# A change to a kernel

A Trainium2 kernel in Tile. Each change is traced through the code before it is run; then its result is given, and at the end why.

## The inputs

From the reference program:

~~~python
kernel_name = 'mk_recurrent_d2_jaxref_r8_8e7c6c'
~~~

The reference program's inputs, by name, type and shape:

~~~text
L0_attn_x: float32 [1, 2048, 128]
L0_attn_Wq: float32 [128, 128]
L0_attn_bq: float32 [128]
L0_attn_Wk: float32 [128, 128]
L0_attn_bk: float32 [128]
L0_attn_Wv: float32 [128, 128]
L0_attn_bv: float32 [128]
L0_ffn_Wqkv: float32 [384, 128]
L0_ffn_bqkv: float32 [384]
L0_ffn_Wo: float32 [128, 128]
L0_ffn_bo: float32 [128]
L0_ffn_g1: float32 [128]
L0_ffn_be1: float32 [128]
L0_ffn_g2: float32 [128]
L0_ffn_be2: float32 [128]
L0_ffn_Wg: float32 [8, 128]
L0_ffn_W1: float32 [8, 128, 512]
L0_ffn_b1: float32 [8, 512]
L0_ffn_W2: float32 [8, 512, 128]
L0_ffn_b2: float32 [8, 128]
L1_attn_W_qkv: float32 [128, 384]
L1_attn_W_out: float32 [128, 128]
L1_ffn_g1: float32 [128]
L1_ffn_g2: float32 [128]
L1_ffn_Wq: float32 [128, 128]
L1_ffn_Wkc: float32 [32, 128]
L1_ffn_Wvc: float32 [32, 128]
L1_ffn_Wo: float32 [128, 128]
L1_ffn_Wr: float32 [8, 128]
L1_ffn_expert_bias: float32 [8]
L1_ffn_sW1: float32 [128, 128]
L1_ffn_sW2: float32 [128, 128]
L1_ffn_sW3: float32 [128, 128]
L1_ffn_eW1: float32 [8, 128, 128]
L1_ffn_eW2: float32 [8, 128, 128]
L1_ffn_eW3: float32 [8, 128, 128]
~~~

## The kernel

This version passes the check below. Parts that the changes do not touch are left out, as marked.

~~~python
import math
from contextlib import ExitStack
import numpy as np
import concourse.bass as bass
import concourse.tile as tile
from concourse import mybir
from concourse.masks import make_identity
from concourse._compat import with_exitstack
F32 = mybir.dt.float32
F32R = mybir.dt.float32r
I32 = mybir.dt.int32
U8 = mybir.dt.uint8
AF = mybir.ActivationFunctionType
ALU = mybir.AluOpType
AX = mybir.AxisListType
PSUM = bass.MemoryType.PSUM
P = 128
T = 2048
NT = T // P
G = 4
NG = NT // G
GW = G * P
E = 8
FC = 4
H0 = 4
DK = P // H0
H1 = 16
HD = P // H1
CS = 64
NC = T // CS
GC = GW // CS
KR = 3 * DK + 2
NS = NT + E - 1
# ... lines 34 to 37 left out
PACKS = {
    "gate0": [("wv", P), ("woT", P), ("wgT", E), ("bv", 1), ("g1", 1), ("be1", 1)],
    "attn0": [("wqT", P), ("wkT", P), ("wvT", P), ("bq", 1), ("bk", 1)],
    "layer1": [
        ("wqkv", 3 * P), ("wout", P), ("wqT", P), ("wkcT", 3 * DK), ("wvcT", DK), ("woT", P),
        ("wrT", E), ("eb", E), ("g1", 1), ("g2", 1),
    ],
}
ROWS = [("bo", P), ("g1", P), ("be1", P), ("g2", P), ("be2", P), ("bv", P)]
@with_exitstack
def two_layers(ctx: ExitStack, tc: tile.TileContext, a: dict, out: bass.AP):
    nc = tc.nc
    consts = ctx.enter_context(tc.tile_pool(name="consts", bufs=1))
    weights = ctx.enter_context(tc.tile_pool(name="weights", bufs=1))
# ... lines 52 to 66 stand in the diff
        eng.dma_start(t, a[name])
        lo = 0
        out = {}
        for part, w in parts:
            out[part] = t[:, lo : lo + w]
            lo += w
        return out
# ... lines 74 to 80 stand in the diff
        rows[name] = rows_t[:, lo : lo + w]
        lo += w
    load_x(2)
    wa0 = pack("attn0", nc.scalar, l0)
    load_x(3)
    ident = consts.tile([P, P], F32, tag="ident", name="ident")
    make_identity(nc, ident)
    causal = consts.tile([P, P], F32, tag="causal", name="causal")
    nc.gpsimd.memset(causal, 0.0)
    nc.gpsimd.affine_select(
        out=causal, in_=causal, compare_op=ALU.is_ge, fill=NEG, base=0,
        pattern=[[-1, P]], channel_multiplier=1,
# ... lines 93 to 95 left out
    nc.gpsimd.affine_select(
        out=before_t, in_=before_t, compare_op=ALU.is_gt, fill=0.0, base=0,
        pattern=[[1, P]], channel_multiplier=-1,
# ... lines 99 to 106 left out
    nc.gpsimd.iota(part_i, pattern=[[0, 1]], base=0, channel_multiplier=1)
# ... lines 108 to 110 left out
    nc.gpsimd.iota(first_i, pattern=[[P, NS]], base=0, channel_multiplier=0)
# ... lines 112 to 124 left out
    def rsqrt(ve, name):
# ... lines 126 to 128 left out
        r = small.tile(shape, F32, tag="rs_r", name=f"r_{name}", bufs=6)
        nc.vector.tensor_scalar(
            r.bitcast(I32), ve.bitcast(I32), -0.5, float(0x5F3759DF), ALU.mult, ALU.add
        )
        nc.vector.tensor_scalar(vh, ve, -0.5, None, ALU.mult)
        for _ in range(3):
            nc.vector.tensor_tensor(t, r, r, ALU.mult)
            nc.vector.tensor_tensor(t, t, vh, ALU.mult)
            nc.vector.scalar_tensor_tensor(r, t, 1.5, r, ALU.add, ALU.mult)
# ... lines 138 to 157 stand in the diff
    def spread(row, shape=(P, G, P)):
        return row.unsqueeze(1).to_broadcast(list(shape))
    def first_of_largest(v, pool, name, nt=NT):
        mx = pool.tile([P, nt], F32, tag=f"fl_mx{nt}", name=f"flm_{name}", bufs=2)
        oh = pool.tile([P, nt, E], F32, tag=f"fl_oh{nt}", name=f"flo_{name}", bufs=2)
        cm = pool.tile([P, nt], F32, tag=f"fl_cm{nt}", name=f"flc_{name}", bufs=2)
        whole = [P, nt, E]
        nc.vector.tensor_reduce(mx, v, AX.X, ALU.max)
        nc.vector.tensor_tensor(oh, v, mx.unsqueeze(2).to_broadcast(whole), ALU.is_equal)
        nc.vector.tensor_tensor(oh, oh, rev.unsqueeze(1).to_broadcast(whole), ALU.mult)
        nc.vector.tensor_reduce(cm, oh, AX.X, ALU.max)
        nc.vector.tensor_tensor(oh, oh, cm.unsqueeze(2).to_broadcast(whole), ALU.is_equal)
        return mx, oh
    def gate_stream(z, s, g, th):
        sl = slice(g * G, (g + 1) * G)
        nc.scalar.activation(th, z[:, sl, :], AF.Tanh, scale=0.5)
        nc.vector.scalar_tensor_tensor(th, th, 1.0, z[:, sl, :], ALU.add, ALU.mult)
        nc.vector.scalar_tensor_tensor(th, th, 0.5, s[:, sl, :], ALU.mult, ALU.mult)
# ... lines 176 to 211 stand in the diff
            nc.tensor.matmul(
                ps[:, j, :], lhsT=xnT[:, n * P : (n + 1) * P], rhs=wf, start=False, stop=True
            )
        r, mr = factors(ps, range(G), 1e-5, f"y0_{g}")
        for j in range(G):
            nc.scalar.activation(
                y[:, g * G + j, :P], ps[:, j, :], AF.Identity,
                bias=mr[:, j : j + 1], scale=r[:, j : j + 1],
            )
    def f_lg(g):
        cols = slice(g * GW, (g + 1) * GW)
# ... lines 223 to 229 stand in the diff
                ps[:, j * E : (j + 1) * E], lhsT=yT[:, n * P : (n + 1) * P], rhs=wg0["wgT"],
                start=True, stop=True,
            )
        nc.vector.tensor_copy(
            lg[:, g * G : (g + 1) * G, :], ps[:, : G * E].rearrange("p (j e) -> p j e", j=G)
# ... lines 235 to 247 stand in the diff
                ps[:, j, :], lhsT=xnT[:, n * P : (n + 1) * P], rhs=wa0["wvT"],
# ... lines 249 to 271 stand in the diff
    cum = l0.tile([P, E * NT + 1], F32, tag="cum", name="cum")
    nc.gpsimd.memset(cum[:, 0:1], 0.0)
    nc.vector.tensor_tensor_scan(
        cum[:, 1:], ones_t, count[:, :P], 0.0, ALU.mult, ALU.add
    )
    lo_e = cum[:, 0 : E * NT].rearrange("p (e n) -> p e n", e=E)[:, :, 0]
    hi_e = cum[:, 1:].rearrange("p (e n) -> p e n", e=E)[:, :, NT - 1]
    room = small.tile([P, E], F32, tag="room", name="room")
# ... lines 280 to 288 left out
    whole = [P, NT, E]
# ... lines 290 to 317 left out
    owned = small.tile([P, NS], F32, tag="owned", name="owned")
    nc.vector.tensor_reduce(owned, owner, AX.X, ALU.add)
    nc.vector.tensor_scalar(owned, owned, float(E - 1), float(P), ALU.min, ALU.mult)
    wrow = l0.tile([P, NS], I32, tag="wrow", name="wrow")
    nc.vector.tensor_scalar(wrow, owned, part_f, None, ALU.add)
    def causal_scores(n):
        width = (n + 1) * P
# ... lines 325 to 334 stand in the diff
                nc.vector.tensor_tensor(d, d, causal, ALU.add)
            nc.vector.tensor_reduce(
                mx[:, i : i + 1], s[:, : hi - lo], AX.X, ALU.max, negate=len(parts) == 1
            )
            held.append((lo, hi, s))
        neg = mx[:, 0:1]
        if len(parts) > 1:
            neg = small.tile([P, 1], F32, tag="neg", name=f"neg{n}")
            nc.vector.tensor_reduce(neg, mx[:, : len(parts)], AX.X, ALU.max, negate=True)
        for lo, hi, s in held:
            nc.scalar.activation(pr[:, lo:hi], s[:, : hi - lo], AF.Exp, bias=neg)
# ... lines 346 to 360 stand in the diff
        turned = turn(0)
        for i, ks in enumerate(blocks):
            pt = turned
            if i + 1 < len(blocks):
                turned = turn(i + 1)
            yield
            for j, k in enumerate(ks):
                nc.tensor.matmul(
                    po[:, : P + 1], lhsT=pt[:, j * P : (j + 1) * P], rhs=val[:, k, :],
                    start=k == 0, stop=k == nk - 1,
                )
        rec = small.tile([P, 1], F32, tag="rec", name=f"rec{n}")
        nc.vector.reciprocal(rec, po[:, P : P + 1])
        nc.vector.scalar_tensor_tensor(
            s0[:, n, :], po[:, :P], rec, rows["bv"], ALU.mult, ALU.add
        )
# ... lines 377 to 390 stand in the diff
                break
    wts, xts, ids, hts = {}, {}, {}, {}
    def expert_weights(t):
        w = l0.tile([P, WROW], F32, tag="wt", name=f"wt{t}", bufs=WAHEAD + 1)
# ... lines 395 to 399 left out
    def expert_rows(t):
        k = min(G, NS - t)
        xr = l0.tile([P, G, P + 1], F32, tag="xr", name=f"xr{t}", bufs=3)
        nc.sync.dma_start(
            xr[:, :k, :],
            sorted_in[t * P : (t + k) * P, :].rearrange("(n p) d -> p n d", p=P),
# ... lines 406 to 412 stand in the diff
        nc.vector.tensor_scalar(
            xt[:, : k * P], tp[:, : k * P], wg0["g1"], wg0["be1"], ALU.mult, ALU.add
        )
        for j in range(k):
            xts[t + j] = xt[:, j * P : (j + 1) * P]
# ... lines 418 to 424 stand in the diff
                ps[:, f * P : (f + 1) * P], lhsT=w[:, f * P : (f + 1) * P], rhs=xts[t],
                start=True, stop=True,
# ... lines 427 to 433 left out
                    ht[:, f, :], ps[:, f * P : (f + 1) * P], bias, 0.0, ALU.add, ALU.max
                )
# ... lines 436 to 442 stand in the diff
                start=f == 0, stop=f == FC - 1,
            )
        o = l0.tile([P, P], F32, tag="eo", name=f"eos{t}", bufs=4)
        nc.vector.tensor_tensor(o, ps[:, :P], w[:, 2 * FC * P + FC :], ALU.add)
        apart(
            nc.gpsimd.indirect_dma_start(
                out=moe_d[:, :], out_offset=bass.IndirectOffsetOnAxis(ap=ids.pop(t), axis=0),
# ... lines 450 to 453 left out
    ca = causal_rows()
# ... lines 455 to 458 left out
    for t in range(NS + 1):
        if t < NS:
            if t % G == 0:
                expert_turn(t, *rowsx)
                if t + G < NS:
                    rowsx = expert_rows(t + G)
            if t + WAHEAD < NS:
                expert_weights(t + WAHEAD)
            expert_first(t)
        if t >= 1:
# ... lines 469 to 476 stand in the diff
        nc.vector.tensor_tensor(y2[:, sl, :], y2[:, sl, :], spread(rows["be1"]), ALU.add)
    for g in range(NG):
        nc.sync.dma_start(
            moe[:, g * G : (g + 1) * G, :],
            moe_d[g * GW : (g + 1) * GW, :].rearrange("(n p) d -> p n d", p=P),
        )
    def z_group(g):
        sl = slice(g * G, (g + 1) * G)
        nc.gpsimd.tensor_tensor(moe[:, sl, :], moe[:, sl, :], y2[:, sl, :], ALU.add)
        tiles = list(range(g * G, (g + 1) * G))
        r, mr = factors(moe, tiles, 1e-5, f"z0_{g}")
        for i, n in enumerate(tiles):
            scale_shift(moe[:, n, :], moe[:, n, :], r[:, i : i + 1], mr[:, i : i + 1])
        yield
# ... lines 491 to 521 stand in the diff
            nc.tensor.transpose(tp[:, j * P : (j + 1) * P], src[:, j, :], ident)
        if scale is not None:
            nc.vector.tensor_scalar(dst, tp, scale, None, ALU.mult)
        else:
            evac(i, dst, tp)
    def onto_tokens(ps, lhs, w, width):
        for j in range(G):
            nc.tensor.matmul(
                ps[:, j * width : (j + 1) * width], lhsT=lhs[:, j * P : (j + 1) * P], rhs=w,
                start=True, stop=True,
# ... lines 532 to 569 stand in the diff
        mr = small.tile([P, 2, G], F32, tag="mr8", name=f"mr_x1_{g}")
        nc.vector.scalar_tensor_tensor(
            mr, mv[:, :, 0].unsqueeze(1).to_broadcast([P, 2, G]), -1.0,
            r.rearrange("p (i j) -> p i j", i=2), ALU.mult, ALU.mult,
        )
        nx = row(f"nx_{g}").rearrange("p (j d) -> p j d", j=G)
        for j in range(G):
            nc.gpsimd.tensor_scalar(
                nx[:, j, :], xs[:, g * G + j, :], r[:, G + j : G + j + 1], mr[:, 1, j : j + 1],
                ALU.mult, ALU.add,
            )
        for j in range(G):
            nc.gpsimd.tensor_scalar(
# ... lines 583 to 603 stand in the diff
        (hmask, [[-HD, H1]], 1, HD),
        (sel1, [[1, GW]], -CS, CS),
    ):
        nc.gpsimd.memset(m, 1.0)
        nc.gpsimd.affine_select(
            out=m, in_=m, compare_op=ALU.is_ge, fill=0.0, base=0,
            pattern=pattern, channel_multiplier=cm,
        )
        nc.gpsimd.affine_select(
            out=m, in_=m, compare_op=ALU.is_ge, fill=0.0, base=w - 1,
            pattern=[[-pattern[0][0], pattern[0][1]]], channel_multiplier=-cm,
        )
    late_f = a1.tile([P, CS], F32, tag="late_f", name="late_f")
    late = a1.tile([P, CS], U8, tag="late", name="late")
    nc.gpsimd.memset(late_f, 1.0)
    for c in range(2):
        v = late_f[c * CS : (c + 1) * CS, :]
        nc.gpsimd.affine_select(
            out=v, in_=v, compare_op=ALU.is_gt, fill=0.0, base=0,
            pattern=[[1, CS]], channel_multiplier=-1,
        )
    nc.vector.tensor_copy(late, late_f)
    masked = a1.tile([P, 1], F32, tag="masked", name="masked")
    nc.gpsimd.memset(masked, -65000.0)
    vbs = []
    for b in range(2):
        vb = a1.tile([P, GC, H1 // 2, 2, HD + 1], F32, tag=f"vb{b}", name=f"vb{b}")
        nc.gpsimd.memset(vb, 0.0)
        for i in range(2):
            nc.gpsimd.memset(vb[i * CS : (i + 1) * CS, :, :, i, HD : HD + 1], 1.0)
        vbs.append(vb)
    cumk = a1.tile([P, NC + 1], F32, tag="cumk", name="cumk")
    cumv = a1.tile([P, NC + 1], F32, tag="cumv", name="cumv")
    nc.vector.memset(cumk[:, 0:1], 0.0)
    nc.vector.memset(cumv[:, 0:1], 0.0)
# ... lines 639 to 644 stand in the diff
        nc.tensor.matmul(ps, lhsT=wqkv1[:, 0:P], rhs=xnT[g], start=True, stop=True)
        nc.scalar.mul(qT, ps, HD**-0.5)
        yield
        ps = bank(f"k1_{g}")
        nc.tensor.matmul(ps, lhsT=wqkv1[:, P : 2 * P], rhs=xnT[g], start=True, stop=True)
        nc.scalar.copy(kT, ps)
        xsum = small.tile([P, GC], F32, tag="xsum", name=f"xsum{g}", bufs=2)
        nc.vector.tensor_reduce(xsum, xnT[g].rearrange("p (c k) -> p c k", k=CS), AX.X, ALU.add)
        yield
        ps = bank(f"m1_{g}")
# ... lines 655 to 668 left out
        ck = a1.tile([P, GC, H1], F32, tag="ckm", name=f"ckm{g}", bufs=2)
# ... lines 670 to 675 left out
        for b in range(2):
            ps = ps_ck.tile([P, G, H1 // 2, 2, HD], F32, tag="ck", name=f"vv_{g}_{b}")
# ... lines 678 to 684 left out
            for i in range(2):
                half = slice(i * CS, (i + 1) * CS)
                nc.scalar.copy(vb[half, b * G : (b + 1) * G, :, i, 0:HD], ps[half, :, :, i, :])
            yield
        tp = bank(f"tp_cv{g}")
        nc.tensor.transpose(tp[:GC, :P], cumv[:, c0 : c0 + GC], ident)
        cv = a1.tile([GC, P], F32, tag="cv", name=f"cv{g}", bufs=2)
        nc.vector.tensor_scalar(cv, tp[:GC, :P], 0.5, None, ALU.mult)
        yield
        return qT, kT, vb, ck, cv
    def chunk_scores(n, have):
        qT, kT = have[0], have[1]
        prs = []
        for b in range(2):
            s = ps_ck.tile(whole, F32, tag="ck", name=f"ls{n}_{b}")
            for i in range(2):
                c = (2 * n + i) % GC
                kx = a1.tile(whole, F32, tag="kx", name=f"kx{n}_{b}_{i}", bufs=4)
                nc.gpsimd.tensor_tensor(
                    kx, kT[:, c * CS : (c + 1) * CS].unsqueeze(1).to_broadcast(whole),
                    hmask[:, b * 8 : (b + 1) * 8].unsqueeze(2).to_broadcast(whole), ALU.mult,
                )
                nc.tensor.matmul(
                    s[i * CS : (i + 1) * CS], lhsT=qT[:, c * CS : (c + 1) * CS], rhs=kx,
                    start=True, stop=True,
                )
            nc.vector.copy_predicated(
                s, late.unsqueeze(1).to_broadcast(whole), masked.unsqueeze(2).to_broadcast(whole)
            )
            mx = small.tile([P, H1 // 2], F32, tag="lmx", name=f"lmx{n}_{b}")
            nc.vector.tensor_reduce(mx, s, AX.X, ALU.max, negate=True)
            pr = a1.tile(whole, F32, tag="lp", name=f"lp{n}_{b}", bufs=4)
            for h in range(H1 // 2):
                nc.scalar.activation(pr[:, h, :], s[:, h, :], AF.Exp, bias=mx[:, h : h + 1])
            prs.append(pr)
            yield
        return prs
    def chunk_close(n, prs, have):
        qT, _, vb, ck, cv = have
        pts = []
        for b in range(2):
            tp = ps_ck.tile([P, G, P], F32, tag="ck", name=f"ltp{n}_{b}")
            for j in range(G):
                nc.tensor.transpose(tp[:, j, :], prs[b][:, 2 * j : 2 * j + 2, :], ident)
            pt = a1.tile([P, G, P], F32, tag="lpt", name=f"lpt{n}_{b}", bufs=3)
# ... lines 730 to 733 left out
        po = bank(f"lo{n}")
        for i in range(2):
            c = (2 * n + i) % GC
            half = slice(i * CS, (i + 1) * CS)
# ... lines 738 to 769 left out
    def chunk_out(g):
        tiles = slice(g * G, (g + 1) * G)
# ... lines 772 to 776 left out
    def chunked():
        before = None
        for g in range(NG):
            have = yield from chunk_group(g)
            for n in range(g * G, (g + 1) * G):
                prs = yield from chunk_scores(n, have)
                if before is not None:
                    yield from chunk_close(*before)
                    if before[0] % G == G - 1:
                        yield from chunk_out(before[0] // G)
                before = (n, prs, have)
        yield from chunk_close(*before)
# ... lines 789 to 804 stand in the diff
        neg = neg.rearrange("p h j -> p (h j)")
        nc.vector.tensor_copy(nhl[:, 0, :], neg)
        nc.vector.tensor_tensor(nhl[:, 1, :], neg, nhl[:, 0, :].bitcast(F32), ALU.subtract)
        yield
        tp = bank(f"tp_n{b}")
        rows = 2 * H0 * G
        nc.tensor.transpose(
            tp[:rows, :P], nhl.rearrange("p i r -> p (i r)").bitcast(F32), ident
        )
# ... lines 814 to 820 stand in the diff
    exs, boths, accs, sums, raw, oTs = {}, {}, {}, {}, {}, {}
    def scores_of(i, h):
        b, k = steps[i]
        if h % 2 == 0:
# ... lines 825 to 831 stand in the diff
        b, k = steps[i]
        if k == 0:
# ... lines 834 to 840 stand in the diff
            raw[b] = row(f"oT2_{b}")
            nc.vector.tensor_copy(raw[b], accs.pop(b))
        if k % 2 == 1:
            boths[i] = []
            for h in range(2):
                both = f1.tile([P, 2, GW], F32, tag="both", name=f"both{b}_{k}_{h}", bufs=3)
                nc.gpsimd.tensor_tensor(both, exs.pop((i - 1, h)), exs.pop((i, h)), ALU.add)
                boths[i].append(both)
# ... lines 849 to 886 left out
    def route(g):
        sl = slice(g * G, (g + 1) * G)
        ps = onto_tokens(bank(f"ao2_{g}"), oTs.pop(g), f1_woT, P)
        nc.vector.tensor_tensor(xn[:, sl, :], ps, xn[:, sl, :], ALU.add)
        yield
        mv = moments(xn, list(range(g * G, (g + 1) * G)), f"r2_{g}")
        ms = small.tile([P, G], F32, tag="ms", name=f"ms_r2_{g}")
        nc.vector.tensor_tensor(ms, mv[:, :, 0], mv[:, :, 0], ALU.mult)
        nc.vector.tensor_tensor(ms, ms, mv[:, :, 1], ALU.add)
        nc.vector.tensor_scalar(ms, ms, 1e-6, None, ALU.add)
        r = rsqrt(ms, f"r2_{g}")
        nx = row(f"nx2_{g}").rearrange("p (j d) -> p j d", j=G)
        for j in range(G):
            nc.vector.tensor_scalar(
# ... lines 901 to 907 stand in the diff
        lg = small.tile([P, G, E], F32, tag="lg1", name=f"lg1s_{g}")
        nc.vector.tensor_tensor(lg, ps, spread(wl1["eb"], (P, G, E)), ALU.add)
        yield
        comb = first_two(g, lg)
        yield
        tp = bank(f"tp_c{g}")
# ... lines 914 to 982 stand in the diff
            if k == 0 and b + 1 < NG:
                pk = peaks(b + 1)
            for h in range(H0):
                scores_of(i, h)
                if h == 1 or h == 3:
                    turns(pk, 2 + (k % 4 == 0))
                    turns(ck, 1)
        if 0 <= i - 1 < len(steps):
# ... lines 991 to 999 stand in the diff
    f1 = {k[7:]: v for k, v in d.items() if k.startswith("L1_ffn_")}
    a0 = {k[8:]: v for k, v in d.items() if k.startswith("L0_attn_")}
    parts = {
        "gate0": {
            "wv": f0["Wqkv"][2 * P : 3 * P], "woT": f0["Wo"].T, "wgT": f0["Wg"].T,
            "bv": col(f0["bqkv"][2 * P : 3 * P]), "g1": col(f0["g1"]), "be1": col(f0["be1"]),
# ... lines 1006 to 1021 left out
    rows = {
# ... lines 1023 to 1062 left out
~~~

## The check

Each version is built for the chip and then run in the instruction-level simulator with its race detector on. The run must end, and the outputs must be finite and agree with the reference within bounds. A version can fail by a data race, a semaphore race, a deadlock, NaN or inf, wrong values, a read of memory that it has not written, or a refusal by the build. The simulator fills memory that was never written with NaN and refuses most reads of bytes that still belong to an earlier tile. Tile gives a tile its slot at its first write; tiles of one tag take their slots in the order in which the code first writes them, while other ready work may be reordered; a deadlock over slots is found when the kernel is built. The race detector takes semaphore waits and drains, with what follows from them, as order. Queue order serves between TensorE's matmuls and transposes, except in the row-tile case below; on another engine it does not order a compute instruction's write after an earlier compute instruction's read, whatever the distance. It also counts as data races, when nothing orders them, two engines on one PSUM bank and 32-partition quadrant, reads included; two matmuls from different row tiles of one tiling mode into one bank and quadrant; and two Pool instructions in which different Q7 cores both read or both write the same 16 partitions, the cores being counted from each operand's start partition. A wait on an engine's compute instruction covers its earlier compute instructions. Most reads of SBUF or PSUM bytes last written under another tensor's name are refused, padding included.

## Change 1, to the kernel above

~~~diff
--- before.py
+++ after.py
@@ -52,15 +52,16 @@
     keep = ctx.enter_context(tc.tile_pool(name="keep", bufs=1))
     small = ctx.enter_context(tc.tile_pool(name="small", bufs=4))
     dram = ctx.enter_context(tc.tile_pool(name="dram", bufs=1, space=bass.MemoryType.DRAM))
-    pss = ctx.enter_context(ExitStack())
-    ps_0 = pss.enter_context(tc.tile_pool(name="ps_0", bufs=8, space=PSUM))
+    ps_av = ctx.enter_context(tc.tile_pool(name="ps_av", bufs=1, space=PSUM))
+    ps_ck = ctx.enter_context(tc.tile_pool(name="ps_ck", bufs=6, space=PSUM))
     xs = keep.tile([P, NT, P], F32, tag="xs", name="xs")
     x_in = a["x"].rearrange("(n p) d -> p n d", p=P)
     def load_x(g):
         sl = slice(g * G, (g + 1) * G)
         nc.sync.dma_start(xs[:, sl, :], x_in[:, sl, :])
-    l0s = ExitStack()
-    l0 = l0s.enter_context(tc.tile_pool(name="l0", bufs=1))
+    c0s, l0s = ExitStack(), ExitStack()
+    c0 = c0s.enter_context(tc.tile_pool(name="c0", bufs=1))
+    l0 = l0s.enter_context(tc.tile_pool(name="l0", bufs=1, side="right"))
     def pack(name, eng, pool):
         parts = PACKS[name]
         t = pool.tile([P, sum(w for _, w in parts)], F32, tag=name, name=name)
@@ -74,7 +75,7 @@
     load_x(0)
     wg0 = pack("gate0", nc.scalar, l0)
     load_x(1)
-    rows_t = l0.tile([P, sum(w for _, w in ROWS)], F32, tag="rows", name="rows")
+    rows_t = c0.tile([P, sum(w for _, w in ROWS)], F32, tag="rows", name="rows")
     nc.scalar.dma_start(rows_t, a["rows"].partition_broadcast(P))
     rows, lo = {}, 0
     for name, w in ROWS:
@@ -138,20 +139,20 @@
         return r
     def factors(src, tiles, eps, name):
         mv = moments(src, tiles, name)
-        ve = small.tile([P, G], F32, tag="rs_ve", name=f"ve_{name}")
+        ve = small.tile([P, len(tiles)], F32, tag="rs_ve", name=f"ve_{name}")
         nc.vector.tensor_scalar(ve, mv[:, :, 1], eps, None, ALU.add)
         r = rsqrt(ve, name)
-        mr = small.tile([P, G], F32, tag="mr", name=f"mr_{name}", bufs=6)
+        mr = small.tile([P, len(tiles)], F32, tag="mr", name=f"mr_{name}", bufs=6)
         nc.vector.scalar_tensor_tensor(mr, mv[:, :, 0], -1.0, r, ALU.mult, ALU.mult)
         return r, mr
     def scale_shift(dst, src, r, mr):
         nc.gpsimd.tensor_scalar(dst, src, r, mr, ALU.mult, ALU.add)
-    def bank0(name):
-        return ps_0.tile([P, GW], F32, tag="b", name=name)
+    def bank(name, pool=None, tag="ck"):
+        return (pool or ps_ck).tile([P, GW], F32, tag=tag, name=name)
     def by_tile(ps):
         return ps.rearrange("p (j d) -> p j d", j=G)
     def transposed(src, g, name):
-        tp = bank0(f"tp_{name}_{g}")
+        tp = bank(f"tp_{name}_{g}")
         for j in range(G):
             nc.tensor.transpose(tp[:, j * P : (j + 1) * P], src[:, g * G + j, :P], ident)
         return tp
@@ -176,36 +177,36 @@
         nc.vector.tensor_tensor(xs[:, sl, :], xs[:, sl, :], th, ALU.add)
     wf = l0.tile([P, P], F32, tag="wf", name="wf")
     bf = l0.tile([1, P], F32, tag="bf", name="bf")
-    ps = bank0("wf_ps")
+    ps = bank("wf_ps")
     nc.tensor.matmul(ps[:, :P], lhsT=wg0["wv"], rhs=wg0["woT"], start=True, stop=True)
     nc.vector.tensor_tensor(wf, ps[:, :P], ident, ALU.add)
-    ps = bank0("bf_ps")
+    ps = bank("bf_ps")
     nc.tensor.matmul(ps[:1, :P], lhsT=wg0["bv"], rhs=wg0["woT"], start=True, stop=True)
     nc.vector.tensor_tensor(bf, ps[:1, :P], rows["bo"][:1, :], ALU.add)
     bq_s = l0.tile([P, 1], F32, tag="bq_s", name="bq_s")
     nc.vector.tensor_scalar(bq_s, wa0["bq"], 1.0 / math.sqrt(P), None, ALU.mult)
     xn = l0.tile([P, NT, P], F32, tag="xn", name="xn0")
     xnT = l0.tile([P, T], F32, tag="xnT", name="xnT0")
-    y = l0.tile([P, NT, P + 1], F32, tag="y", name="y0")
+    y = c0.tile([P, NT, P + 1], F32, tag="y", name="y0")
     yT = l0.tile([P, T], F32, tag="yT", name="yT0")
     lg = l0.tile([P, NT, E], F32, tag="lg", name="lg0")
-    qT = l0.tile([P, T], F32, tag="qT", name="qT0")
-    kT = l0.tile([P, T], F32, tag="kT", name="kT0")
-    val = l0.tile([P, NT, P + 1], F32, tag="val", name="val0")
-    s0 = l0.tile([P, NT, P], F32, tag="s0", name="s0")
+    qT = c0.tile([P, T], F32, tag="qT", name="qT0")
+    kT = c0.tile([P, T], F32, tag="kT", name="kT0")
+    val = c0.tile([P, NT, P + 1], F32, tag="val", name="val0")
+    s0 = c0.tile([P, NT, P], F32, tag="s0", name="s0")
     nc.gpsimd.memset(val[:, :, P : P + 1], 1.0)
     nc.gpsimd.iota(
         y[:, :, P : P + 1].bitcast(I32), pattern=[[P, NT]], base=0, channel_multiplier=1
     )
-    def f_x(g):
-        tiles = list(range(g * G, (g + 1) * G))
-        r, mr = factors(xs, tiles, 1e-5, f"x0_{g}")
+    def f_x(i):
+        tiles = list(range(i * NT // 2, (i + 1) * NT // 2))
+        r, mr = factors(xs, tiles, 1e-5, f"x0_{i}")
         for i, n in enumerate(tiles):
             scale_shift(xn[:, n, :], xs[:, n, :], r[:, i : i + 1], mr[:, i : i + 1])
     def f_y(g):
         cols = slice(g * GW, (g + 1) * GW)
         nc.scalar.copy(xnT[:, cols], transposed(xn, g, "xn0"))
-        ps = by_tile(bank0(f"y0_{g}"))
+        ps = by_tile(bank(f"y0_{g}"))
         for j in range(G):
             n = g * G + j
             nc.tensor.matmul(ps[:, j, :], lhsT=ones_t[:1, :], rhs=bf, start=True, stop=False)
@@ -223,7 +224,7 @@
         nc.scalar.activation(
             yT[:, cols], transposed(y, g, "y0"), AF.Identity, bias=wg0["be1"], scale=wg0["g1"]
         )
-        ps = bank0(f"lg0_{g}")
+        ps = bank(f"lg0_{g}")
         for j in range(G):
             n = g * G + j
             nc.tensor.matmul(
@@ -235,13 +236,13 @@
         )
     def f_qkv(g):
         cols = slice(g * GW, (g + 1) * GW)
-        ps = bank0(f"q0_{g}")
+        ps = bank(f"q0_{g}")
         nc.tensor.matmul(ps, lhsT=wa0["wqT"], rhs=xnT[:, cols], start=True, stop=True)
         nc.scalar.activation(qT[:, cols], ps, AF.Identity, bias=bq_s, scale=1.0 / math.sqrt(P))
-        ps = bank0(f"k0_{g}")
+        ps = bank(f"k0_{g}")
         nc.tensor.matmul(ps, lhsT=wa0["wkT"], rhs=xnT[:, cols], start=True, stop=True)
         nc.scalar.activation(kT[:, cols], ps, AF.Identity, bias=wa0["bk"])
-        ps = by_tile(bank0(f"v0_{g}"))
+        ps = by_tile(bank(f"v0_{g}"))
         for j in range(G):
             n = g * G + j
             nc.tensor.matmul(
@@ -249,23 +250,28 @@
                 start=True, stop=True,
             )
         nc.scalar.copy(val[:, g * G : (g + 1) * G, 0:P], ps)
+    f_x(0)
+    f_x(1)
     for s in range(NG + 2):
-        for lag, f in ((2, f_lg), (1, f_y), (0, f_x)):
+        for lag, f in ((2, f_lg), (0, f_y), (1, f_qkv)):
             if 0 <= s - lag < NG:
                 f(s - lag)
     sorted_in = dram.tile([SLOTS, P + 1], F32, tag="sorted_in", name="sorted_in")
     moe_d = dram.tile([T + SLOTS, P], F32, tag="moe_d", name="moe_d")
-    blank = l0.tile([P, NS, P + 1], F32, tag="blank", name="blank")
-    nc.gpsimd.memset(blank, 0.0)
-    nc.gpsimd.iota(
-        blank[:, :, P : P + 1].bitcast(I32), pattern=[[P, NS]], base=T, channel_multiplier=1
-    )
-    nc.sync.dma_start(sorted_in.rearrange("(n p) d -> p n d", p=P), blank)
+    slots = sorted_in.rearrange("(n p) d -> p n d", p=P)
+    for lo, hi in ((0, 12), (12, NS)):
+        blank = c0.tile([P, 12, P + 1], F32, tag="probs", name=f"blank{lo}", bufs=2)
+        nc.gpsimd.memset(blank, 0.0)
+        nc.gpsimd.iota(
+            blank[:, :, P : P + 1].bitcast(I32), pattern=[[P, 12]], base=T + lo * P,
+            channel_multiplier=1,
+        )
+        nc.sync.dma_start(slots[:, lo:hi, :], blank[:, : hi - lo, :])
     _, sel = first_of_largest(lg, l0, "g0")
     sel2 = sel.rearrange("p n e -> p (n e)")
-    ahead = bank0("ahead")
+    ahead = bank("ahead")
     nc.tensor.matmul(ahead[:, :P], lhsT=before_t, rhs=sel2, start=True, stop=True)
-    count = bank0("count")
+    count = bank("count")
     nc.tensor.matmul(
         count[:, :P], lhsT=ones_t, rhs=sel.rearrange("p n e -> p e n"), start=True, stop=True
     )
@@ -325,10 +331,10 @@
         q = qT[:, n * P : (n + 1) * P]
         parts = [(lo, min(lo + GW, width)) for lo in range(0, width, GW)]
         mx = small.tile([P, NG], F32, tag="mx", name=f"mx{n}")
-        pr = l0.tile([P, T], F32, tag="probs", name=f"probs{n}", bufs=2)
+        pr = c0.tile([P, T], F32, tag="probs", name=f"probs{n}", bufs=2)
         held = []
         for i, (lo, hi) in enumerate(parts):
-            s = bank0(f"s{n}_{i}")
+            s = bank(f"s{n}_{i}")
             nc.tensor.matmul(s[:, : hi - lo], lhsT=q, rhs=kT[:, lo:hi], start=True, stop=True)
             if hi == width:
                 d = s[:, hi - lo - P : hi - lo]
@@ -346,15 +352,15 @@
         return pr
     def causal_close(n, pr):
         nk = n + 1
-        po = bank0(f"av{n}")
+        po = bank(f"av{n}", ps_av, ("av2", "to2")[n % 2])
         blocks = [list(range(lo, min(lo + G, nk))) for lo in range(0, nk, G)]
         def turn(i):
-            tp = bank0(f"pt{n}_{i}")
+            tp = bank(f"pt{n}_{i}")
             for j, k in enumerate(blocks[i]):
                 nc.tensor.transpose(
                     tp[:, j * P : (j + 1) * P], pr[:, k * P : (k + 1) * P], ident
                 )
-            pt = l0.tile([P, GW], F32, tag="pt", name=f"pts{n}_{i}", bufs=3)
+            pt = c0.tile([P, GW], F32, tag="pt", name=f"pts{n}_{i}", bufs=3)
             w = len(blocks[i]) * P
             evac(i + 1, pt[:, :w], tp[:, :w])
             return pt
@@ -377,14 +383,15 @@
     def causal_rows():
         before = None
         for n in range(NT):
-            if n % G == 0:
-                f_qkv(n // G)
             pr = causal_scores(n)
             yield
             if before is not None:
                 yield from causal_close(*before)
+                closed.append(before[0])
             before = (n, pr)
         yield from causal_close(*before)
+        closed.append(before[0])
+    closed = []
     def turns(gen, n):
         for _ in range(n):
             if next(gen, "end") == "end":
@@ -406,7 +413,7 @@
         )
         return xr, k
     def expert_turn(t, xr, k):
-        tp = bank0(f"xt{t}")
+        tp = bank(f"xt{t}")
         for j in range(k):
             nc.tensor.transpose(tp[:, j * P : (j + 1) * P], xr[:, j, :P], ident)
         xt = l0.tile([P, GW], F32, tag="xt", name=f"xts{t}", bufs=2)
@@ -418,7 +425,7 @@
             ids[t + j] = xr[:, j, P : P + 1].bitcast(I32)
     def expert_first(t):
         w = wts[t]
-        ps = bank0(f"eh{t}")
+        ps = bank(f"eh{t}")
         ht = l0.tile([P, FC, P], F32, tag="ht", name=f"ht{t}", bufs=2)
         for f in range(FC):
             nc.tensor.matmul(
@@ -436,7 +443,7 @@
         hts[t] = ht
     def expert_second(t):
         w, ht = wts.pop(t), hts.pop(t)
-        ps = bank0(f"eo{t}")
+        ps = bank(f"eo{t}")
         for f in range(FC):
             nc.tensor.matmul(
                 ps[:, :P], lhsT=ht[:, f, :], rhs=w[:, (FC + f) * P : (FC + f + 1) * P],
@@ -469,8 +476,9 @@
             expert_second(t - 1)
         if t % 2 == 0:
             turns(ca, 1)
-    moe = l0.tile([P, NT, P], F32, tag="xn", name="moe")
-    y2 = l0.tile([P, NT, P], F32, tag="y2", name="y2")
+    l0s.close()
+    moe = c0.tile([P, NT, P], F32, tag="moe", name="moe")
+    y2 = c0.tile([P, NT, P], F32, tag="y2", name="y2")
     for g in range(NG):
         sl = slice(g * G, (g + 1) * G)
         nc.vector.tensor_tensor(y2[:, sl, :], y[:, sl, :P], spread(rows["g1"]), ALU.mult)
@@ -491,31 +499,24 @@
         nc.vector.tensor_tensor(moe[:, sl, :], moe[:, sl, :], spread(rows["g2"]), ALU.mult)
         nc.gpsimd.tensor_tensor(moe[:, sl, :], moe[:, sl, :], spread(rows["be2"]), ALU.add)
         yield
-        th = l0.tile([P, G, P], F32, tag="th", name=f"th0_{g}", bufs=2)
+        while len(closed) < (g + 1) * G:
+            turns(ca, 1)
+        th = c0.tile([P, G, P], F32, tag="th", name=f"th0_{g}", bufs=2)
         gate_stream(moe, s0, g, th)
         yield
-    for g in range(NG):
-        for _ in z_group(g):
-            turns(ca, 4)
-    turns(ca, 1000)
-    l0s.close()
     wl1 = pack("layer1", nc.sync, weights)
     wqkv1, wout1 = wl1["wqkv"], wl1["wout"]
     f1_wqT, f1_wkc, f1_wvcT, f1_woT = wl1["wqT"], wl1["wkcT"], wl1["wvcT"], wl1["woT"]
     f1_g1, f1_g2, f1_wrT = wl1["g1"], wl1["g2"], wl1["wrT"]
-    pss.close()
     xn = keep.tile([P, NT, P], F32, tag="xn1", name="xn1")
     s1 = keep.tile([P, NT, P], F32, tag="s1", name="s1")
     comb_d = dram.tile([NG, E, GW], F32, tag="comb_d", name="comb_d")
     parts_d = dram.tile([NG, 2, P, GW], F32, tag="parts_d", name="parts_d")
-    f1 = ctx.enter_context(tc.tile_pool(name="f1", bufs=1))
-    a1 = ctx.enter_context(tc.tile_pool(name="a1", bufs=1))
-    ps_av = ctx.enter_context(tc.tile_pool(name="ps_av", bufs=1, space=PSUM))
-    ps_ck = ctx.enter_context(tc.tile_pool(name="ps_ck", bufs=5, space=PSUM))
-    def bank(name, pool=None, tag="ck"):
-        return (pool or ps_ck).tile([P, GW], F32, tag=tag, name=name)
+    r1 = ctx.enter_context(tc.tile_pool(name="r1", bufs=1, side="right", reuse_waits="tile"))
+    a1s = ExitStack()
+    a1 = a1s.enter_context(tc.tile_pool(name="a1", bufs=1, side="right", reuse_waits="tile"))
     def row(name, dtype=F32):
-        return f1.tile([P, GW], dtype, tag="row", name=name, bufs=11)
+        return r1.tile([P, GW], dtype, tag="row", name=name, bufs=9)
     def flip(dst, src, name, scale=None, i=0):
         tp = bank(f"tp_{name}")
         for j in range(G):
@@ -532,38 +533,22 @@
             )
         return ps[:, : G * width].rearrange("p (j w) -> p j w", j=G)
     xnT, nx2T, nxT = {}, {}, {}
-    qs = f1.tile([KR, NG, H0, GW], F32R, tag="qs", name="qs")
-    ks = f1.tile([KR, T], F32R, tag="ks", name="ks")
+    qs = {0: r1.tile([KR, H0, GW], F32R, tag="qs0", name="qs0")}
+    ks = r1.tile([KR, T], F32R, tag="ks", name="ks")
     nc.gpsimd.memset(ks[3 * DK :, :].bitcast(F32), 1.0)
-    val = f1.tile([P, NT, DK], F32, tag="val", name="val2")
+    val2 = r1.tile([P, NT, DK], F32, tag="val", name="val2")
     ones = ones_t[:, :DK]
-    def queries(g):
-        ps = bank(f"q2_{g}")
-        nc.tensor.matmul(ps, lhsT=f1_wqT, rhs=nxT.pop(g), start=True, stop=True)
-        scale = 1.0 / math.sqrt(DK)
-        qh, ql = row(f"qh_{g}", F32R), row(f"ql_{g}", F32R)
-        nc.scalar.mul(qh, ps, scale)
-        nc.vector.scalar_tensor_tensor(ql, ps, scale, qh.bitcast(F32), ALU.mult, ALU.subtract)
-        if g == 0:
-            for h in range(H0):
-                part = slice(h * DK, (h + 1) * DK)
-                for i, t in enumerate((qh, qh, ql)):
-                    nc.sync.dma_start(
-                        qs[i * DK : (i + 1) * DK, g, h, :].bitcast(F32), t[part, :].bitcast(F32)
-                    )
-            return
-        for i, t in enumerate((qh, ql)):
-            nc.sync.dma_start(parts_d[g, i], t.bitcast(F32))
+    def load_queries(g):
         for i, j in enumerate((0, 0, 1)):
             nc.sync.dma_start(
-                qs[i * DK : (i + 1) * DK, g, :, :].bitcast(F32),
+                qs[g][i * DK : (i + 1) * DK, :, :].bitcast(F32),
                 parts_d[g, j].rearrange("(h k) t -> k h t", h=H0),
             )
-    for g in range(NG):
+    def front(g):
         cols = slice(g * GW, (g + 1) * GW)
         tiles = slice(g * G, (g + 1) * G)
         mv = moments(xs, list(range(g * G, (g + 1) * G)), f"x1_{g}")
-        ve = small.tile([P, 2 * G], F32, tag="rs_ve8", name=f"ve_x1_{g}")
+        ve = small.tile([P, 2 * G], F32, tag="rs_ve", name=f"ve_x1_{g}")
         nc.vector.tensor_scalar(ve[:, :G], mv[:, :, 1], 1e-5, None, ALU.add)
         nc.vector.tensor_scalar(ve[:, G:], mv[:, :, 1], 1.0 + 1e-6, 1e-11, ALU.mult, ALU.add)
         r = rsqrt(ve, f"x1_{g}")
@@ -583,21 +568,30 @@
                 xn[:, g * G + j, :], xs[:, g * G + j, :], r[:, j : j + 1], mr[:, 0, j : j + 1],
                 ALU.mult, ALU.add,
             )
-        nxT[g] = row(f"nxT_{g}")
-        flip(nxT[g], nx, f"nx_{g}", scale=f1_g1)
+        yield
+        nxT = row(f"nxT_{g}")
+        flip(nxT, nx, f"nx_{g}", scale=f1_g1)
         ps = bank(f"k2_{g}")
-        nc.tensor.matmul(ps[: 3 * DK, :], lhsT=f1_wkc, rhs=nxT[g], start=True, stop=True)
+        nc.tensor.matmul(ps[: 3 * DK, :], lhsT=f1_wkc, rhs=nxT, start=True, stop=True)
         nc.scalar.copy(ks[: 3 * DK, cols], ps[: 3 * DK, :])
         low = slice(DK, 2 * DK)
         nc.vector.tensor_tensor(ks[low, cols], ps[low, :], ks[low, cols].bitcast(F32), ALU.subtract)
-        nc.scalar.copy(val[:, tiles, :], onto_tokens(bank(f"v2_{g}"), nxT[g], f1_wvcT, DK))
+        yield
+        ps = bank(f"q2_{g}")
+        nc.tensor.matmul(ps, lhsT=f1_wqT, rhs=nxT, start=True, stop=True)
+        scale = 1.0 / math.sqrt(DK)
+        qh, ql = row(f"qh_{g}", F32R), row(f"ql_{g}", F32R)
+        nc.scalar.mul(qh, ps, scale)
+        nc.vector.scalar_tensor_tensor(ql, ps, scale, qh.bitcast(F32), ALU.mult, ALU.subtract)
+        for i, t in enumerate((qh, ql)):
+            nc.sync.dma_start(parts_d[g, i], t.bitcast(F32))
         if g == 0:
-            queries(0)
-    for g in range(NG):
-        xnT[g] = keep.tile([P, GW], F32, tag="xT", name=f"xnT1_{g}", bufs=NG + 1)
-        flip(xnT[g], xn[:, g * G : (g + 1) * G, :], f"xn1_{g}", i=1)
-    for g in range(1, NG):
-        queries(g)
+            load_queries(0)
+        yield
+        nc.scalar.copy(val2[:, tiles, :], onto_tokens(bank(f"v2_{g}"), nxT, f1_wvcT, DK))
+        xnT[g] = keep.tile([P, GW], F32, tag="xT", name=f"xnT1_{g}", bufs=NG)
+        flip(xnT[g], xn[:, tiles, :], f"xn1_{g}", i=1)
+        yield
     hmask = a1.tile([P, H1], F32, tag="hmask", name="hmask")
     sel1 = a1.tile([GC, GW], F32, tag="sel1", name="sel1")
     for m, pattern, cm, w in (
@@ -639,6 +633,8 @@
     whole = [P, H1 // 2, CS]
     def chunk_group(g):
         c0 = g * GC
+        while g not in xnT:
+            yield
         qT = a1.tile([P, GW], F32, tag="qT", name=f"qT1_{g}", bufs=2)
         kT = a1.tile([P, GW], F32, tag="kT", name=f"kT1_{g}", bufs=2)
         ps = bank(f"q1_{g}")
@@ -789,16 +785,17 @@
         yield from chunk_out(NG - 1)
     def peaks(b):
         mx = small.tile([P, H0, G, NG], F32, tag="mx2", name=f"mx2_{b}", bufs=2)
-        for h in range(H0):
+        for i, h in [(i, h) for i in range(NG) for h in range(H0)]:
+            while i not in xnT:
+                yield
             for j in range(G):
-                q = qs[: 3 * DK, b, h, j * P : (j + 1) * P]
-                for i in range(NG):
-                    s = bank(f"pk{b}_{h}_{j}_{i}")
-                    nc.tensor.matmul(
-                        s, lhsT=q, rhs=ks[: 3 * DK, i * GW : (i + 1) * GW], start=True, stop=True
-                    )
-                    nc.vector.tensor_reduce(mx[:, h, j, i : i + 1], s, AX.X, ALU.max)
-                    yield
+                q = qs[b][: 3 * DK, h, j * P : (j + 1) * P]
+                s = bank(f"pk{b}_{h}_{j}_{i}")
+                nc.tensor.matmul(
+                    s, lhsT=q, rhs=ks[: 3 * DK, i * GW : (i + 1) * GW], start=True, stop=True
+                )
+                nc.vector.tensor_reduce(mx[:, h, j, i : i + 1], s, AX.X, ALU.max)
+                yield
         neg = small.tile([P, H0, G], F32, tag="neg2", name=f"neg2_{b}", bufs=2)
         nhl = small.tile([P, 2, H0 * G], F32R, tag="nhl", name=f"nhl_{b}", bufs=2)
         nc.vector.tensor_reduce(neg, mx, AX.X, ALU.max, negate=True)
@@ -814,7 +811,7 @@
         nt = small.tile([rows, P], F32R, tag="nt", name=f"nt_{b}", bufs=2)
         nc.vector.tensor_copy(nt, tp[:rows, :P])
         nc.sync.dma_start(
-            qs[3 * DK :, b, :, :].rearrange("i h (j q) -> i (h j) q", q=P).bitcast(F32),
+            qs[b][3 * DK :, :, :].rearrange("i h (j q) -> i (h j) q", q=P).bitcast(F32),
             nt.bitcast(F32),
         )
     steps = [(b, k) for b in range(NG) for k in range(NT)]
@@ -825,7 +822,7 @@
             exs[i, h // 2] = f1.tile([P, 2, GW], F32, tag="ex", name=f"ex{b}_{k}_{h}", bufs=7)
         s = bank(f"st{b}_{k}_{h}")
         nc.tensor.matmul(
-            s, lhsT=ks[:, k * P : (k + 1) * P], rhs=qs[:, b, h, :], start=True, stop=True
+            s, lhsT=ks[:, k * P : (k + 1) * P], rhs=qs[b][:, h, :], start=True, stop=True
         )
         nc.scalar.activation(exs[i, h // 2][:, h % 2, :], s, AF.Exp)
     def values_of(i):
@@ -834,7 +831,7 @@
             accs[b] = bank(f"av2{b}", ps_av, "av2")
         for h in range(H0):
             nc.tensor.matmul(
-                accs[b][h * DK : (h + 1) * DK, :], lhsT=val[:, k, :], rhs=exs[i, h // 2][:, h % 2, :],
+                accs[b][h * DK : (h + 1) * DK, :], lhsT=val2[:, k, :], rhs=exs[i, h // 2][:, h % 2, :],
                 start=k == 0, stop=k == NT - 1,
             )
         if k == NT - 1:
@@ -901,7 +898,7 @@
                 nx[:, j, :], xn[:, g * G + j, :], r[:, j : j + 1], None, ALU.mult
             )
         yield
-        nx2T[g] = keep.tile([P, GW], F32, tag="xT", name=f"nx2T_{g}", bufs=NG + 1)
+        nx2T[g] = keep.tile([P, GW], F32, tag="xT", name=f"nx2T_{g}", bufs=NG)
         flip(nx2T[g], nx, f"nx2_{g}", scale=f1_g2)
         yield
         ps = onto_tokens(bank(f"lg1_{g}"), nx2T[g], f1_wrT, E)
@@ -914,69 +911,27 @@
         for j in range(G):
             nc.tensor.transpose(tp[:E, j * P : (j + 1) * P], comb[:, j, :], ident)
         ct = small.tile([E, GW], F32, tag="ct", name=f"ct{g}", bufs=2)
-        nc.vector.tensor_scalar(ct, tp[:E, :], 0.5, None, ALU.mult)
+        nc.vector.tensor_copy(ct, tp[:E, :])
         nc.sync.dma_start(comb_d[g], ct)
         yield
-    def expert_in(g, e):
-        w = f1.tile([P, 3, P], F32, tag="ew", name=f"ew{g}_{e}", bufs=3)
-        nc.sync.dma_start(w, a["f1_experts"][:, e])
-        c = None
-        if e > 0:
-            c = row(f"cb{g}_{e}")
-            nc.sync.dma_start(c, comb_d[g, e - 1].partition_broadcast(P))
-        return w, c
-    def experts(g):
-        acc = bank(f"eo1_{g}", ps_av, "eo1")
-        def close(e, w, h):
-            nc.tensor.matmul(acc, lhsT=w[:, 2, :], rhs=h, start=e == 0, stop=e == E)
-        ready = [expert_in(g, 0), expert_in(g, 1)]
-        before = None
-        for e in range(E + 1):
-            w, c = ready.pop(0)
-            if e + 2 <= E:
-                ready.append(expert_in(g, e + 2))
-            gate = bank(f"g{g}_{e}")
-            nc.tensor.matmul(gate, lhsT=w[:, 0, :], rhs=nx2T[g], start=True, stop=True)
-            up = bank(f"u{g}_{e}")
-            nc.tensor.matmul(up, lhsT=w[:, 1, :], rhs=nx2T[g], start=True, stop=True)
-            h = row(f"h1_{g}_{e}")
-            nc.scalar.activation(h, gate, AF.Tanh, scale=0.5)
-            nc.vector.scalar_tensor_tensor(h, h, 1.0, gate, ALU.add, ALU.mult)
-            if e == 0:
-                nc.vector.scalar_tensor_tensor(h, h, 0.5, up, ALU.mult, ALU.mult)
-            else:
-                nc.vector.tensor_tensor(h, h, up, ALU.mult)
-                nc.gpsimd.tensor_tensor(h, h, c, ALU.mult)
-            yield
-            if before is not None:
-                close(*before)
-                yield
-            before = (e, w, h)
-        close(*before)
-        sl = slice(g * G, (g + 1) * G)
-        moe = row(f"moe1_{g}")
-        nc.scalar.copy(moe, acc)
-        yield
-        tp = ps_ck.tile([P, G, P], F32, tag="ck", name=f"tp_moe{g}")
-        for j in range(G):
-            nc.tensor.transpose(tp[:, j, :], moe[:, j * P : (j + 1) * P], ident)
-        nc.vector.tensor_tensor(xn[:, sl, :], tp, xn[:, sl, :], ALU.add)
-        yield
-        th = row(f"th_{g}").rearrange("p (j d) -> p j d", j=G)
-        gate_stream(xn, s1, g, th)
-        nc.sync.dma_start(out.rearrange("(n p) d -> p n d", p=P)[:, sl, :], xs[:, sl, :])
-    def gates():
-        for g in range(NG):
-            while g not in oTs:
-                yield
-            yield from route(g)
-            yield from experts(g)
-    ck = chunked()
-    pk = peaks(0)
+    ck, pk = chunked(), peaks(0)
+    for g in range(NG):
+        for _ in z_group(g):
+            turns(ca, 2)
+            turns(pk, 2)
+        for _ in front(g):
+            turns(ca, 2)
+            turns(pk, 2)
+    turns(ca, 1000)
+    c0s.close()
+    f1 = ctx.enter_context(tc.tile_pool(name="f1", bufs=1, reuse_waits="tile"))
+    for g in range(1, NG):
+        qs[g] = f1.tile([KR, H0, GW], F32R, tag=f"qs{g}", name=f"qs{g}")
+        load_queries(g)
     for i in range(NG * H0 * G + 2):
         turns(pk, 1)
         turns(ck, 1)
-    ga = gates()
+    ta = iter(())
     for i in range(len(steps) + 3):
         if i < len(steps):
             b, k = steps[i]
@@ -991,9 +946,56 @@
             values_of(i - 1)
         if 0 <= i - 3 < len(steps) and steps[i - 3][1] % 2 == 1:
             totals_of(i - 3)
-        turns(ga, 2)
+            if steps[i - 3][1] == NT - 1:
+                ta = route(steps[i - 3][0])
+        if i < len(steps):
+            turns(ta, 1)
     turns(ck, 1000)
-    turns(ga, 1000)
+    a1s.close()
+    turns(ta, 100)
+    mo = ctx.enter_context(tc.tile_pool(name="mo", bufs=1, side="right", reuse_waits="tile"))
+    f1_w = mo.tile([P, E + 1, 3, P], F32, tag="f1_w", name="f1_w")
+    for lo in range(0, E + 1, 3):
+        nc.sync.dma_start(f1_w[:, lo : lo + 3], a["f1_experts"][:, lo : lo + 3])
+    def expert(g, e):
+        if e > 0:
+            c = mo.tile([P, GW], F32, tag="cb", name=f"cb{g}_{e}", bufs=3)
+            nc.sync.dma_start(c, comb_d[g, e - 1].partition_broadcast(P))
+        gate = bank(f"g{g}_{e}")
+        nc.tensor.matmul(gate, lhsT=f1_w[:, e, 0, :], rhs=nx2T[g], start=True, stop=True)
+        up = bank(f"u{g}_{e}")
+        nc.tensor.matmul(up, lhsT=f1_w[:, e, 1, :], rhs=nx2T[g], start=True, stop=True)
+        h = mo.tile([P, GW], F32, tag="h1", name=f"h1_{g}_{e}", bufs=4)
+        nc.scalar.activation(h, gate, AF.Silu)
+        nc.vector.tensor_tensor(h, h, up, ALU.mult)
+        if e > 0:
+            nc.gpsimd.tensor_tensor(h, h, c, ALU.mult)
+        return h
+    def second(g, e, h):
+        if e == 0:
+            accs[g] = bank(f"eo1_{g}", ps_av, ("av2", "to2")[g % 2])
+        nc.tensor.matmul(accs[g], lhsT=f1_w[:, e, 2, :], rhs=h, start=e == 0, stop=e == E)
+        if e < E:
+            return
+        sl = slice(g * G, (g + 1) * G)
+        m = mo.tile([P, GW], F32, tag="h1", name=f"moe1_{g}", bufs=4)
+        nc.scalar.copy(m, accs.pop(g))
+        tp = ps_ck.tile([P, G, P], F32, tag="ck", name=f"tp_moe{g}")
+        for j in range(G):
+            nc.tensor.transpose(tp[:, j, :], m[:, j * P : (j + 1) * P], ident)
+        nc.vector.tensor_tensor(xn[:, sl, :], tp, xn[:, sl, :], ALU.add)
+        nc.scalar.activation(xn[:, sl, :], xn[:, sl, :], AF.Silu)
+        nc.vector.tensor_tensor(xn[:, sl, :], xn[:, sl, :], s1[:, sl, :], ALU.mult)
+        nc.vector.tensor_tensor(xs[:, sl, :], xs[:, sl, :], xn[:, sl, :], ALU.add)
+        nc.sync.dma_start(out.rearrange("(n p) d -> p n d", p=P)[:, sl, :], xs[:, sl, :])
+    before = []
+    for g in range(NG):
+        for e in range(E + 1):
+            before.append((g, e, expert(g, e)))
+            if len(before) > 2:
+                second(*before.pop(0))
+    for b in before:
+        second(*b)
 def _layout(d):
     col = lambda b: b.reshape(P, 1)
     f0 = {k[7:]: v for k, v in d.items() if k.startswith("L0_ffn_")}
~~~

### Trace

1. The diff in order.
- Pools: `ps_0` (8 banks) becomes `ps_av` (tags `av2`, `to2`) plus `ps_ck` with 6 bufs; `l0` splits into `c0` (left) and `l0` (`side="right"`); `rows` moves to `c0`.
- `factors` sizes `ve` and `mr` by `len(tiles)`; `bank0` becomes `bank`.
- `y, qT, kT, val, s0` move to `c0`; `f_x` takes halves of 8 tiles; `f_qkv` runs up front.
- `blank` is cut into two 12-slot tiles under tag `probs`.
- Causal rows record `closed` and use `ps_av`; `l0s.close()` comes earlier; `moe`, `y2`, `th` go to `c0`.
- `f1` splits into `r1`, `a1`, `f1`, `mo`; rows go from 11 to 9, `xT` from 5 to 4; `qs` becomes per-group tiles.
- The layer-1 front becomes a generator, with layer-0 rows and `peaks` interleaved.
- Experts run after attention, with `AF.Silu`, `f1_w`, `cb`, `h1`.

2. PSUM. `ps_av` has two tags at one bank each, `ps_ck` has 6: 8 banks, all there are. The old `eo1` tag is gone, since `eo1_{g}` takes `("av2", "to2")[g % 2]`. The largest hold is `causal_scores(15)`, with 4 score banks and no yield before their Exp reads; 4 of 6 fit. `peaks` and `front` consume each bank before yielding. Space in PSUM closes.

3. Could `av{n}` and later accumulators block each other? `av0` is in `av2`, `av1` in `to2`, `av2` in `av2` again, and so on; rows close in order. `turns(ca, 1000)` ends them before `accs[0]` takes `av2`. In the last phase `eo1_2` takes `av2` after `nc.scalar.copy(m, accs.pop(0))`. No cycle here.

4. Layer-0 order. At s=0 `f_y(0)`, at s=1 `f_y(1)` and `f_qkv(0)`, at s=2 `f_lg(0)`, `f_y(2)`, `f_qkv(1)`; at s=5 `f_lg(3)`. `f_qkv(3)` runs at s=4, after `f_y(3)` wrote `xnT`. `f_x(0)` covers tiles 0 to 7 and `f_x(1)` 8 to 15. `moments` is in left-out lines, so its handling of 8 tiles is not visible.

5. Does a closure read a renamed tile? Deferred causal rows use `qT`, `kT`, `val`, `s0`, all in `c0` and not rebound, because the layer-1 values are now `val2`. `xn` and `xnT` are rebound only after all `f_*` calls. `chunk_group` has its own local `c0`, and `peaks` its own `rows`. Names hold.

6. `blank`: 12 × 129 × 4 = 6192 bytes in an 8192-byte `probs` slot. Trip 1 stores slots 0 to 11 with base T; trip 2 has base T + 1536 and stores `blank[:, :11]` into 12 to 22. Every slot is written once.

7. Is `s0` complete before `gate_stream`? For g=0 the loop runs until `closed` holds 4; for g=3 until 16, and the last append follows the final `causal_close`, before the generator ends. Each append comes after the `s0[:, n, :]` write. This read is covered.

8. `peaks(0)` starts early. `while i not in xnT` stops it until `front(0)` has traced `load_queries(0)`, the `ks` columns and `xnT[0]`. It then does 16 products for i=0, later the others. The 66 turns after `c0s.close()` cover whatever remains, at most the 64 products and a tail yield, so the `nt` store is traced before `scores_of(0, 0)`. For g=1..3 `load_queries` reads `parts_d[g]`, written in `front(g)`, before `peaks(1)` starts. Data order is sound.

9. Tag `xT` has 4 slots, so `nx2T[0]` needs the end of `xnT[0]`'s reads. Route 0 starts at i=18, after 66 turns of `ck` and two more per step, about 104. Group 0 is opened by its first turns, so those reads come far earlier. Routes 0 and 1 have 16 steps each, route 2 has 14, and a route has a handful of printed yields. The last route is finished by `turns(ta, 100)`. That `totals_of` sets `oTs` is in left-out lines.

10. Experts. Old: tanh form gives 2·silu, with 0.5 on `ct` and on e=0. New: Silu, unscaled `ct`, no 0.5. Values agree, and the output gate is likewise silu(xn)·s1 + xs. `h1` has 4 slots: two newer `h`, the popped one and `m`. `cb` with 3 is freed by each Pool product. GpSimd touches only SBUF operands. ScalarE reads PSUM and writes SBUF, which is allowed.

11. SBUF, per partition. `c0`: 3072 + 8256 + 8192 + 8192 + 8256 + 8192 + 16384 + 6144 + 8192 + 8192 + 4096 = 87168. `r1`: 18432 + 8192 + 8192 + 2048 = 36864. Printed `a1`: about 44768, of which only `hmask`, `sel1`, `late_f`, `late`, `masked`, `vb0/1`, `cumk`, `cumv`, about 12 KiB, are made before `c0s.close()`. `keep` 32768, `weights` 3656, four known constants 2048.

12. The Trainium skill gives about 208 KiB usable, 212992. If all of `a1` is reserved at its opening, step 11 gives about 207270, and `small` adds at least `ct` 4096, `nt` 1024, `mx2` 512 and more, passing the limit slightly. If space is taken as tags first appear, the `c0` phase needs some 33 KiB less, and after the close `f1` (24576 + 28672 + 12288 = 65536) replaces `c0`, which fits. The printed lines do not settle which rule holds, so this stays a risk.

13. Pool nesting: right side `l0` closes before `r1`, `a1` opens after `r1` and closes before `mo`; left `c0` closes before `f1`. Each is last in, first out.

14. Weighing. No race, unwritten read or cycle followed from a step. The only open fault is a build refusal over SBUF, under one reading of the reservation. The riskiest new access is `gate_stream(moe, s0, g, th)` reading deferred rows, closed by `while len(closed) < (g + 1) * G`. The forecast is a pass, with refusal for space as the leading alternative.

Verdict before the run: it passes the check (chance of passing: 62 in 100).

### Result

The version was refused by the build.

~~~text
ValueError: Not enough space for pool "a1" with 43.71875 kb per partition, max_allocated=0 in MemoryType.SB. There was 36.03125 kb per partition left
  Pool allocated at kernel.py:517
  line 1060, in kernel: two_layers(tc, aps, out)
~~~

## Trying a fix

Step 12's first reading holds: pool "a1" is reserved whole while c0 is open. Its 43.71875 kb is step 11's 44768 bytes, against 36.03125 kb left. A repair must keep the per-group tags, 32768 bytes, out until c0s.close(); all their users are generators resumed only afterwards.

~~~diff
--- before.py
+++ after.py
@@ -925,4 +925,7 @@
     turns(ca, 1000)
     c0s.close()
+    a1 = a1s.enter_context(
+        tc.tile_pool(name="a1_work", bufs=1, side="right", reuse_waits="tile")
+    )
     f1 = ctx.enter_context(tc.tile_pool(name="f1", bufs=1, reuse_waits="tile"))
     for g in range(1, NG):
~~~

The first a1 keeps 12000 bytes, about 11.7 kb of 36.03. Closing c0 returns 85.1 kb, leaving about 109.4 for 32 kb of working tiles and 64 kb of printed f1 tags. The closures look a1 up when they run, and a1s closes both pools in reverse order. Left-out f1 tags have about 13 kb. The main risk is a later race or slot deadlock that the refusal hid, in the reused bytes or the nine row slots. Chance of passing: 72 in 100.

The patched version passed the check.

The run confirms that moving the per-group tiles into a pool opened after `c0s.close()` removes the refusal, and the hidden fault the forecast feared did not show; it was not run on a chip. The patch cures the fault and takes back no line of the change. It gives up early room: some working bytes must now wait for `c0`'s. "A repair must keep the per-group tags" out is too strong: freeing 7872 bytes elsewhere in the pools open then also satisfies the sum.

## Why change 1 failed

The rule that decides: a pool's whole extent, tags first written much later included, must fit beside every pool still open when it is opened. It comes from the build, whose message counts `kx`, `lp` and `lpt` at the opening of `a1`. Before the change, `l0s.close()` stood ahead of that opening, so the layer-0 tiles and `a1` never coexisted.

On a chip. The build refuses this version, so no program exists and nothing reaches a chip.

The trace in hindsight. Step 12 went wrong, and step 14 followed it. Step 12 found that reserving all of `a1` at its opening passes the limit, then left open a reading where space is taken "as tags first appear", and the pass rested on that reading.

The printed layout speaks against it. `a1` is opened on the right straight after `r1`, before `r1`'s `row`, `ks` and `val` tiles are made, and the tags of both then interleave. Pools stacked on one side need their extents known when the next is placed.

The bytes were also left unfinished. The parts in step 11 sum to 207272, leaving about 5,500 below the limit of about 212,800. From `small`, `ct` 4096, `nt` 1024, `mx2` 512 and `nhl` 256 already make 5888, so on the first reading passing the limit was certain from printed tags. The message puts the shortfall at 7.6875 kb, 7872 bytes, which is more than the "slightly" of step 12. Step 11's total for `a1` already includes the 32-byte padding, but its 3656 for `weights` does not (3680 padded), a minor matter. Two further slips bear on nothing: step 1 lists `a1` among the parts split from `f1`, though it was already its own pool, and step 12's "33 KiB" is 32768 bytes, 32 KiB. The patched version passing agrees with the first reading: with those 32768 bytes opened later, the build accepts the layout.

To carry over. When a change opens a pool while an earlier phase's pool is still open, charge each pool its full extent, later tags included, and finish the byte sum with every printed tag of the small pools.
